# A change to a kernel

A Trainium2 kernel in raw Bass. Each change is traced through the code before it is run; then its result is given, and at the end why.

## The inputs

From the reference program:

~~~python
kernel_name = 'mk_prb_d1_jaxref_r8_5d4ddb'
_drawn_inputs = setup_inputs
def setup_inputs(seed: int=0):
    np.random.seed(seed)
    _w = jnp.asarray
    def _L0_attn_setup():
        import jax, jax.numpy as jnp
        import numpy as np
        B, S, D = (2, 256, 128)
        H, DH = (16, 64)
        SCALE = DH ** (-0.5)
        key = jax.random.key(seed)
        ks = jax.random.split(key, 5)
        def w(k, shape):
            return jax.random.normal(k, shape, dtype=jnp.float32) * 0.02
        return {'x': jax.random.normal(ks[0], (B, S, D), dtype=jnp.float32), 'Wq': w(ks[1], (D, H * DH)), 'Wk': w(ks[2], (D, H * DH)), 'Wv': w(ks[3], (D, H * DH)), 'Wo': w(ks[4], (H * DH, D)), 'bo': jnp.zeros((D,), dtype=jnp.float32)}
    _L0_attn_in = _L0_attn_setup()
    def _L0_ffn_setup():
        import jax, jax.numpy as jnp
        import numpy as np
        B, T, D, E = (4, 128, 128, 8)
        HD = 4 * D
        key = jax.random.key(seed)
        k1, k2, k3, k4 = jax.random.split(key, 4)
        std = 0.5 * D ** (-0.5)
        bound = 3.0 ** 0.5 * std
        x = jax.random.normal(k1, (B, T, D), dtype=jnp.float32)
        router_w = jax.random.normal(k2, (E, D), dtype=jnp.float32) * 0.02
        expert_fc = jax.random.uniform(k3, (E, D, HD), dtype=jnp.float32, minval=-bound, maxval=bound)
        expert_proj = jax.random.normal(k4, (E, D, HD), dtype=jnp.float32) * 0.02
        return {'x': x, 'router_w': router_w, 'expert_fc': expert_fc, 'expert_proj': expert_proj}
    _L0_ffn_in = _L0_ffn_setup()
    _d = {'L0_attn_x': _L0_attn_in['x'], 'L0_attn_Wq': _L0_attn_in['Wq'], 'L0_attn_Wk': _L0_attn_in['Wk'], 'L0_attn_Wv': _L0_attn_in['Wv'], 'L0_attn_Wo': _L0_attn_in['Wo'], 'L0_attn_bo': _L0_attn_in['bo'], 'L0_ffn_router_w': _L0_ffn_in['router_w'], 'L0_ffn_expert_fc': _L0_ffn_in['expert_fc'], 'L0_ffn_expert_proj': _L0_ffn_in['expert_proj']}
    _x0 = _d['L0_attn_x']
    _d['L0_attn_x'] = jax.random.normal(jax.random.fold_in(jax.random.key(seed), 1), (1, 2048, 128), dtype=_x0.dtype)
    del _x0
    return _d
def setup_inputs(seed=0):
    import zlib
    import numpy as np
    out = dict(_drawn_inputs(seed))
    spreads = {'L0_attn_bo': (0.0, 0.316)}
    factors = {'L0_attn_Wq': 8.0, 'L0_attn_Wk': 8.0, 'L0_attn_Wv': 8.0, 'L0_attn_Wo': 8.0}
    for name, (base, spread) in spreads.items():
        noise = np.random.default_rng([zlib.crc32(name.encode()), seed]).standard_normal(out[name].shape)
        drawn = base * np.exp(spread * noise) if base else spread * noise
        out[name] = jnp.asarray(drawn.astype(out[name].dtype))
    for name, factor in factors.items():
        out[name] = (out[name] * factor).astype(out[name].dtype)
    return out
~~~

## The kernel

This version passes the check below. Parts that the changes do not touch are left out, as marked.

~~~python
from contextlib import ExitStack
import numpy as np
import concourse.bass as bass
from concourse import mybir
F32 = mybir.dt.float32
F32R = mybir.dt.float32r
U32 = mybir.dt.uint32
I32 = mybir.dt.int32
ALU = mybir.AluOpType
ACT = mybir.ActivationFunctionType
AX = mybir.AxisListType
S, D, H, DH = 2048, 128, 16, 64
E, HD = 8, 512
P = 128
NT = S // P
QB = 512
JB = S // QB
TB = QB // P
PAIRS = H // 2
NB = PAIRS * JB
NC = HD // P
SCALE = DH ** -0.5
EPS = 1e-5
class Lin:
    def __init__(self, off, coef=0, i=None):
        self.off, self.coef, self.i = off, (coef if i is not None else 0), i
    def __add__(self, k):
        return Lin(self.off + k, self.coef, self.i)
    def __sub__(self, k):
        return self + (-k)
    def __floordiv__(self, k):
        assert self.coef % k == 0
        return Lin(self.off // k, self.coef // k, self.i)
    def __mod__(self, k):
        assert self.coef % k == 0
        return self.off % k
    def place(self, a, r=0):
        v = a * self.off + r
        return v if self.i is None else self.i * (a * self.coef) + v
    def times(self, a, r=0):
        assert self.i is None or a * self.off + r >= 1
        return self.place(a, r)
def wait(eng, sem, value):
    if isinstance(value, int) and value <= 0:
        return
    eng.wait_ge(sem, value)
# ... lines 47 to 49 left out
UNITS = 16
RING = 4
AT_DEN, AT_KV, AT_Q, AT_WO, AT_NM, AT_T = 2, (4, 10), 6, 8, 12, 13
# ... lines 53 to 59 left out
def layer(nc, x, wq, wk, wv, wo, bo, router_wT, fc, projT, out):
    with ExitStack() as ctx:
        def sb(name, shape, dt=F32):
            return ctx.enter_context(nc.sbuf_tensor(name, shape, dt))
        def sem(name):
            return ctx.enter_context(nc.semaphore(name))
        def bank(name, n=1):
            return ctx.enter_context(nc.psum_tensor(name, [P, n * QB], F32))
        Y = sb("Y", [P, NT, D])
        xT, xhi, xlo = sb("xT", [P, S]), sb("xhi", [P, S], F32R), sb("xlo", [P, S], F32R)
        ident, ones = sb("ident", [P, P]), sb("ones", [P, P])
        own = [slice(0, DH), slice(DH, P)]
        other = [slice(DH, P), slice(0, DH)]
        maxrow = [slice(DH, DH + 1), slice(0, 1)]
        K1, K2 = ([[sb(f"{n}_{k}{h}", [P, S], F32R) for h in range(2)] for k in range(2)] for n in ("K1", "K2"))
        Q1, Q2 = ([[sb(f"{n}_{k}{h}", [P, QB], F32R) for h in range(2)] for k in range(JB)] for n in ("Q1", "Q2"))
        V = [sb(f"V{k}", [P, NT, P]) for k in range(2)]
        qhi, qlo, khi, klo = (sb(n, [P, QB], F32R) for n in ("qhi", "qlo", "khi", "klo"))
        wraw = [sb(f"wraw{k}", [P, 3, P]) for k in range(2)]
        whi = [sb(f"whi{k}", [P, 2, P], F32R) for k in range(2)]
        wlo = [sb(f"wlo{k}", [P, 2, P], F32R) for k in range(2)]
        wo_s = [sb(f"wo{k}", [P, D]) for k in range(2)]
# ... lines 82 to 88 stand in the diff
        top, slot = sb("top", [P, NT]), sb("slot", [P, NT], U32)
        tiles_of, end, start_ = (sb(n_, [P, E]) for n_ in ("tiles_of", "end", "start"))
        past, owner, owner_i = sb("past", [P, TILES, E]), sb("owner", [P, TILES]), sb("owner_i", [P, TILES], I32)
        before_p, gate = sb("before_p", [P, P]), sb("gate", [P, E, NT])
        falling, tokens_in, tile_no, one_e = (
            sb(n_, [P, k]) for n_, k in (("falling", E), ("tokens_in", NT), ("tile_no", TILES), ("one_e", E)))
        tok, tokT, w1, w2 = sb("tok", [P, D]), sb("tokT", [P, P]), sb("w1", [P, HD]), sb("w2", [P, NC, D])
        up, hid, res = sb("up", [P, NC * P]), sb("hid", [P, NC * P]), sb("res", [P, D])
        sorted_x = nc.dram_tensor("sorted_x", (TILES * P, D), F32, kind="Internal").ap()
        sorted_y = nc.dram_tensor("sorted_y", (TILES * P, D), F32, kind="Internal").ap()
        osb, rd, on = sb("osb", [P, QB]), sb("rd", [P, QB]), sb("on", [P, QB])
        mx, nm = sb("mx", [P, 2, UNITS]), sb("nm", [P, 2, UNITS // 2])
        mrow = sb("mrow", [UNITS // 2, P], F32R)
        MB = [bank(f"MB{k}", 2) for k in range(2)]
        SB = [bank(f"SB{h}") for h in range(2)]
        OB, XB = bank("OB"), bank("XB")
        t_s, t_m, t_pv, t_q, t_k, t_v, t_den, t_wo, t_nm = (
            sem(f"t_{n}") for n in ("s", "m", "pv", "q", "k", "v", "den", "wo", "nm"))
        a_e, a_o, a_q, a_k, a_w, a_v, a_nm = (sem(f"a_{n}") for n in ("e", "o", "q", "k", "w", "v", "nm"))
        v_m, v_nm, v_q, v_k, v_w, v_a, v_rd, v_y = (
# ... lines 109 to 116 stand in the diff
            sem(n_) for n_ in ("d_tile", "t_tok", "t_up", "t_down", "a_tok", "a_up", "a_res", "g_hid", "d_res", "d_back", "v_back"))
        d_q, d_nm = ([sem(f"d_{n}{k}") for k in range(JB)] for n in ("q", "nm"))
        d_k, d_w, d_wo = ([sem(f"d_{n}{k}") for k in range(2)] for n in ("k", "w", "wo"))
        d_out = sem("d_out")
        QD, KD = 6 * 16, 6 * 16
        def unit(n, kt):
            g = UNITS + kt + LEAD
            return n + g // UNITS, g % UNITS
        def added(n, kt):
            return n.times(NT - 1, max(kt, 1))
        def kv_jobs(n):
            j = n % JB
            return [("k" if j < 2 else "v", n // JB + 1, 2 * (j % 2) + c) for c in range(2)]
        def schedule(eng, first, block, last):
            first()
            block(Lin(0))
            with eng.Fori(0, TURNS) as i:
                for b in range(1, LOOP + 1):
                    block(Lin(b, LOOP, i))
            for n in range(1 + LOOP * TURNS, NB):
                block(Lin(n))
            last()
        def before(n, limit):
            return n.i is not None or n.off < limit
        def q_ready(eng, m):
# ... lines 142 to 147 stand in the diff
            return a[:, j * TB:(j + 1) * TB, :]
        def over(a, n):
            return a.unsqueeze(2).to_broadcast([P, a.shape[1], n])
        def under(a, n):
            return a.unsqueeze(1).to_broadcast([P, n, a.shape[1]])
        def has_tile(n):
            return n.i is not None or 0 < n.off <= TILES
        with nc.Block() as block:
            @block.sync
            def _(sp):
                def load_w(pair):
                    k, cols = pair % 2, bass.ds(address(sp, pair.place(P)), P)
                    wait(sp, t_v, pair.times(JB, -JB))
                    for n, w in enumerate((wq, wk, wv)):
                        sp.dma_start(wraw[k][:, n, :], w[:, cols]).then_inc(d_w[k], 16)
                def load_wo(pair):
                    rows = bass.ds(address(sp, pair.place(P)), P)
                    if pair.i is not None or pair.off:
                        wait(sp, t_wo, pair.times(JB, 1 - JB))
                    sp.dma_start(wo_s[pair % 2][:, :], wo[rows, :]).then_inc(d_wo[pair % 2], 16)
                def copy(dst, src, s):
                    sp.dma_start(dst.bitcast(F32), src.bitcast(F32)).then_inc(s, 16)
                def spread_q(m):
                    k = m % JB
                    wait(sp, v_q, m.times(1, 1))
                    for h in range(2):
                        copy(Q1[k][h][own[h], :], qhi[own[h], :], d_q[k])
                        copy(Q2[k][h][own[h], :], qhi[own[h], :], d_q[k])
                        copy(Q1[k][h][other[h], :], qlo[own[h], :], d_q[k])
                def spread_k(pair, c):
                    k, q = pair % 2, slice(c * QB, (c + 1) * QB)
                    wait(sp, v_k, pair.times(JB, c + 1))
                    for h in range(2):
# ... lines 181 to 186 stand in the diff
                    wait(sp, g_c, 1)
                    for h in range(2):
                        copy(Q2[k][h][maxrow[h], :], mrow[h * TB:(h + 1) * TB, :], d_nm[k])
                def load_tile(r):
                    e = sp.value_load(owner_i[0:1, bass.ds(r.place(1), 1)], min_val=0, max_val=E - 1)
                    sp.dma_start(tok[:, :], sorted_x[bass.ds(r.place(P), P), :]).then_inc(d_tile, 16)
                    sp.dma_start(w1[:, :], fc[bass.ds(e, 1), :, :].rearrange("e d h -> d (e h)")).then_inc(d_tile, 16)
                    sp.dma_start(w2[:, :, :], projT[bass.ds(e, 1), :, :].rearrange("e (c p) d -> p (e c) d", p=P))\
                      .then_inc(d_tile, 16)
                def store_tile(r):
                    wait(sp, a_res, r.times(1, 1))
                    sp.dma_start(sorted_y[bass.ds(r.place(P), P), :], res[:, :]).then_inc(d_res, 16)
                def first():
                    xv = x.rearrange("o (t p) d -> p (o t) d", p=P)
                    for j in range(JB):
                        sp.dma_start(chunk(Y, j), chunk(xv, j)).then_inc(d_x[j], 16)
# ... lines 203 to 215 stand in the diff
                    pair = n // JB
                    if has_tile(n):
# ... lines 218 to 234 stand in the diff
                        place_max(n + 1)
                def last():
                    ov = out.rearrange("o (t p) d -> p (o t) d", p=P)
                    for j in range(JB):
                        sp.wait_ge(v_y, NB - JB + j + 1)
                        sp.dma_start(ov[:, j * TB:(j + 1) * TB, :], Y[:, j * TB:(j + 1) * TB, :]).then_inc(d_out, 16)
                    sp.wait_ge(d_out, 16 * JB)
                schedule(sp, first, one, last)
            @block.gpsimd
            def _(pool):
                def add(n, kt):
# ... lines 246 to 252 left out
                    pool.tensor_tensor(a[:, :], src[:, :], EX[1][kt % RING][:, :], ALU.add).then_inc(g_a, 1)
                def normalise(n):
                    wait(pool, v_rd, n.times(1, 1))
                    wait(pool, a_o, n.times(1, 1))
                    pool.tensor_tensor(on[:, :], osb[:, :], rd[:, :], ALU.mult).then_inc(g_on, 1)
                def square(r):
                    wait(pool, a_up, r.times(1, 1))
                    pool.tensor_tensor(hid[:, :], up[:, :], up[:, :], ALU.mult).then_inc(g_hid, 1)
                def indexed(k):
                    return bass.IndirectOffsetOnAxis(ap=slot[:, k:k + 1], axis=0)
                def sort_tokens(ks):
                    pool.wait_ge(v_slot, 1)
                    pool.wait_ge(d_res, 16)
                    for k in ks:
                        pool.indirect_dma_start(sorted_x, indexed(k), xn[:, k, :], None).then_inc(d_sort, 16)
                def fetch_results(ks):
                    pool.wait_ge(d_res, 16 * (TILES + 1))
                    pool.wait_ge(t_pv, NT * (NB - JB))
                    for k in ks:
                        pool.indirect_dma_start(V[0][:, k, :], None, sorted_y, indexed(k)).then_inc(d_back, 16)
                def first():
                    pool.memset(res[:, :], 0.0).then_inc(g_i, 1)
                    pool.memset(eps[:, :], EPS).then_inc(g_i, 1)
                    pool.memset(ident[:, :], 0.0).then_inc(g_i, 1)
                    pool.wait_ge(g_i, 3)
                    pool.affine_select(out=ident[:, :], in_=ident[:, :], compare_op=ALU.not_equal, fill=1.0,
                                       base=0, pattern=[[-1, P]], channel_multiplier=1).then_inc(g_i, 1)
                    pool.memset(ones[:, :], 1.0).then_inc(g_i, 1)
                    pool.wait_ge(g_i, 5)
# ... lines 282 to 286 left out
                    for a, n, step, base in ((falling, E, -1, E), (tokens_in, NT, P, 0), (tile_no, TILES, 1, 0)):
                        ins = pool.iota(a[:, :], [[step, n]], base=base, channel_multiplier=0,
                                        allow_small_or_imprecise_dtypes=True)
                    ins.then_inc(g_i, 1)
                    pool.wait_ge(g_i, 6)
                    ins = []
                    for h in range(2):
                        for k in range(2):
                            pool.memset(K2[k][h][other[h], :].bitcast(F32), 0.0)
                        for k in range(JB):
                            ins.append(pool.memset(Q2[k][h][other[h], :].bitcast(F32), 0.0))
                    ins[-1].then_inc(g_c, 1)
                    pool.wait_ge(g_c, 1)
                    for h in range(2):
                        for k in range(2):
                            ins = pool.memset(K2[k][h][maxrow[h], :].bitcast(F32), 1.0)
                    ins.then_inc(g_c, 1)
# ... lines 304 to 310 stand in the diff
                        add(n, kt)
                        if kt == 5 and not (n.i is None and n.off == 0):
                            normalise(n - 1)
                        if kt == AT_UP + 1 and has_tile(n):
                            square(n - 1)
                        if kt >= 8 and n.i is None and n.off == 0:
                            sort_tokens((2 * kt - NT, 2 * kt - NT + 1))
                        if n.i is None and n.off == NB - JB:
                            fetch_results((kt,) if kt > 1 else (0, 1))
                schedule(pool, first, one, lambda: normalise(Lin(NB - 1)))
            @block.scalar
            def _(act):
                def exps(n, kt):
                    for h in range(2):
# ... lines 325 to 329 left out
                        act.activation(EX[h][kt % RING][:, :], SB[h][:, :], ACT.Exp).then_inc(a_e, 1)
                def split_w(pair):
                    k = pair % 2
                    wait(act, d_w[k], (pair // 2).times(48, 48))
                    wait(act, t_q, pair.times(JB, -JB))
                    act.activation(whi[k][:, :, :], wraw[k][:, 0:2, :], ACT.Copy).then_inc(a_w, 1)
                def high_q(m, XB=XB):
                    wait(act, t_q, m.times(1, 1))
                    if before(m, 1) and m.i is None:
                        pass
                    else:
                        q_ready(act, m - 1)
                    act.activation(qhi[:, :], XB[:, :], ACT.Copy, scale=SCALE).then_inc(a_q, 1)
                def kv(kind, pair, c, XB=XB):
                    if kind == "k":
                        wait(act, t_k, pair.times(JB, c + 1))
                        if c:
                            wait(act, d_k[pair % 2], (pair // 2).times(JB * KD, c * KD))
                        elif not (pair.i is None and pair.off == 0):
                            k_ready(act, pair - 1)
                        act.activation(khi[:, :], XB[:, :], ACT.Copy).then_inc(a_k, 1)
                    else:
                        wait(act, t_v, pair.times(JB, c + 1))
                        wait(act, t_pv, pair.times(NT * JB, 1 - NT * JB))
                        act.activation(V[pair % 2][:, c * TB:(c + 1) * TB, :].rearrange("p t d -> p (t d)"), XB[:, :],
                                       ACT.Copy).then_inc(a_v, 1)
                def max_rows(m):
                    wait(act, t_nm, m.times(1, 1))
                    if not (m.i is None and m.off == 0):
                        old = m - 1
                        wait(act, d_nm[old % JB], (old // JB).times(32, 32))
                    act.activation(mrow[:, :], XB[0:UNITS // 2, 0:P], ACT.Copy).then_inc(a_nm, 1)
                def take_o(n):
# ... lines 363 to 381 stand in the diff
                def rectify(r):
                    wait(act, t_up, r.times(1, 1))
                    act.activation(up[:, :], XB[:, :], ACT.Relu).then_inc(a_up, 1)
                def take_result(r):
                    wait(act, t_down, r.times(1, 1))
# ... lines 387 to 401 stand in the diff
                            if kind == "v":
                                kv("v", Lin(0), c)
                            else:
                                high_q(Lin(c))
                    max_rows(Lin(0))
                def one(n):
                    for kt in range(NT):
# ... lines 409 to 416 left out
                        if kt == 0 and not (n.i is None and n.off == 0):
                            take_o(n - 1)
                        if kt == 1 and n % JB == 0 and before(n, NB - JB):
                            split_w(n // JB + 1)
                        if kt in AT_KV and before(n, NB - JB):
                            kv(*kv_jobs(n)[AT_KV.index(kt)])
                        if kt == AT_Q and before(n, NB - 3):
                            high_q(n + 3)
                        if kt == AT_T and before(n, NB - 1):
                            max_rows(n + 1)
# ... lines 427 to 435 stand in the diff
                    dve.tensor_reduce(nm[:, m % 2, :], mx[:, m % 2, :].rearrange("p (a b) -> p a b", b=2), AX.X,
                                      ALU.max, negate=True).then_inc(v_nm, 1)
                def add(n, kt):
                    a = acc[0][n % 2]
                    wait(dve, a_e, n.times(2 * NT, 2 * kt + 1))
                    if kt == 1:
                        src = EX[0][0]
                    else:
                        wait(dve, v_a, n.times(NT - 1, kt - 1))
                        src = a
                    dve.tensor_tensor(a[:, :], src[:, :], EX[0][kt % RING][:, :], ALU.add).then_inc(v_a, 1)
                def low_w(pair):
# ... lines 448 to 472 stand in the diff
                    ins.then_inc(v_r, 1)
                    dve.wait_ge(v_r, routed[0])
                def choose():
                    logit = XB[:, 0:NT * E].rearrange("p (t e) -> p e t", e=E)
                    by_tile = logit.rearrange("p e t -> p t e")
                    dve.wait_ge(t_lg, 1)
                    dve.wait_ge(g_i, 6)
                    step(dve.tensor_reduce(top[:, :], by_tile, AX.X, ALU.max))
                    step(dve.tensor_tensor(pick[:, :, :], logit, under(top[:, :], E), ALU.is_equal))
                    step(dve.tensor_tensor(pick[:, :, :], pick[:, :, :], over(falling[:, :], NT), ALU.mult))
                    step(dve.tensor_reduce(top[:, :], pick[:, :, :].rearrange("p e t -> p t e"), AX.X, ALU.max))
# ... lines 484 to 507 left out
                def take_back(j):
                    dve.wait_ge(d_back, 16 * NT)
                    dve.wait_ge(v_y, NB - JB)
                    dve.tensor_tensor(chunk(Y, j), chunk(Y, j), chunk(V[0], j), ALU.add).then_inc(v_back, 1)
                def low_q(m, XB=XB):
                    wait(dve, a_q, m.times(1, 1))
                    dve.scalar_tensor_tensor(out=qlo[:, :], in0=XB[:, :], scalar=SCALE, in1=qhi[:, :],
                                             op0=ALU.mult, op1=ALU.subtract).then_inc(v_q, 1)
                def low_k(pair, c, XB=XB):
                    wait(dve, a_k, pair.times(JB, c + 1))
                    dve.tensor_tensor(klo[:, :], XB[:, :], khi[:, :], ALU.subtract).then_inc(v_k, 1)
                def invert(n):
                    wait(dve, t_den, n.times(1, 1))
                    dve.reciprocal(rd[:, :], XB[:, :]).then_inc(v_rd, 1)
                def sum_up(n):
                    wait(dve, t_wo, n.times(1, 1))
                    if n.i is None and n.off == NB - JB:
                        dve.wait_ge(v_back, JB)
# ... lines 526 to 545 stand in the diff
                    for u in range(LEAD - 1):
                        maxima(Lin(1), u)
                def one(n):
                    start = n.i is None and n.off == 0
                    for kt in range(NT):
                        m, u = unit(n, kt - 1)
                        if before(m, NB):
                            maxima(m, u)
                        if kt > 1:
                            add(n, kt - 1)
                        if kt == 0 and not start:
                            add(n - 1, NT - 1)
# ... lines 558 to 561 left out
                        if kt in AT_KV and before(n, NB - JB):
                            kind, pair, c = kv_jobs(n)[AT_KV.index(kt)]
# ... lines 564 to 573 left out
                        if kt == AT_WO:
                            if start:
                                dve.wait_ge(g_y, JB)
                            else:
                                sum_up(n - 1)
                        if kt == AT_NM and before(n, NB - 1):
                            minus_max(n + 1)
                def last():
                    add(Lin(NB - 1), NT - 1)
                    invert(Lin(NB - 1))
                    sum_up(Lin(NB - 1))
                schedule(dve, first, one, last)
            @block.tensor
            def _(pe):
                freed = [None]
                def take_spare(sem_, value):
                    if freed[0]:
# ... lines 591 to 601 stand in the diff
                    pe.wait_ge(d_c, 32)
                    for k in range(NT):
                        mm = pe.matmul(XB[:, k * E:(k + 1) * E], xT[:, k * P:(k + 1) * P], rw[:, :], start=True, stop=True)
                    mm.then_inc(t_lg, 1)
                def ranks():
                    take_spare(v_mask, 2)
                    pe.wait_ge(g_i, 6)
# ... lines 609 to 612 left out
                def turn_tokens(r):
                    take_spare(a_tok, r.times(1, 1))
                    wait(pe, d_tile, r.times(48, 48))
                    pe.transpose(XB[:, 0:P], tok[:, :], ident[:, :]).then_inc(t_tok, 1)
                def expert_up(r):
                    take_spare(a_up, r.times(1, 1))
                    wait(pe, a_tok, r.times(1, 1))
                    for c in range(NC):
                        mm = pe.matmul(XB[:, c * P:(c + 1) * P], w1[:, c * P:(c + 1) * P], tokT[:, :], start=True, stop=True)
                    mm.then_inc(t_up, 1)
                def expert_down(r):
                    take_spare(a_res, r.times(1, 1))
                    wait(pe, g_hid, r.times(1, 1))
                    for c in range(NC):
                        mm = pe.matmul(XB[:, 0:D], hid[:, c * P:(c + 1) * P], w2[:, c, :], start=(c == 0), stop=(c == NC - 1))
                    mm.then_inc(t_down, 1)
                def scores(n, kt):
                    par, k, keys = (n // JB) % 2, n % JB, slice(kt * P, (kt + 1) * P)
                    for h in range(2):
                        wait(pe, a_e, n.times(2 * NT, 2 * kt + h - 1))
                        if kt == 0:
                            q_ready(pe, n)
                        pe.matmul(SB[h][:, :], K1[par][h][:, keys], Q1[k][h][:, :], start=True, stop=False)
                        if kt == 0 and h == 0:
# ... lines 637 to 652 stand in the diff
                    wait(pe, a_e, n.times(2 * NT, 2 * kt + 2))
                    if kt == 0:
                        wait(pe, a_o, n.times(1))
                        wait(pe, a_v, (n // JB).times(JB, JB))
                    for h in range(2):
                        mm = pe.matmul(OB[own[h], :], V[(n // JB) % 2][:, kt, own[h]], EX[h][kt % RING][:, :],
                                       start=(kt == 0), stop=(kt == NT - 1))
                    mm.then_inc(t_pv, 1)
                def split_product(w, par, c, XB):
                    q = slice(c * QB, (c + 1) * QB)
                    pe.matmul(XB[:, :], whi[par][:, w, :], xhi[:, q], start=True, stop=False)
                    pe.matmul(XB[:, :], wlo[par][:, w, :], xhi[:, q], start=False, stop=False)
                    return pe.matmul(XB[:, :], whi[par][:, w, :], xlo[:, q], start=False, stop=True)
                def make_q(m, bank=XB):
                    if bank is XB:
                        take_spare(v_q, m.times(1, 1))
                    wait(pe, v_w, (m // JB).times(1, 1))
                    split_product(0, (m // JB) % 2, m % JB, bank).then_inc(t_q, 1)
                def make_kv(kind, pair, c, bank=XB):
                    if kind == "k":
# ... lines 673 to 675 left out
                        split_product(1, pair % 2, c, bank).then_inc(t_k, 1)
                    else:
                        take_spare(a_v, pair.times(JB, c + 1))
                        wait(pe, d_w[pair % 2], (pair // 2).times(48, 48))
                        for k in range(TB):
                            tok = slice((c * TB + k) * P, (c * TB + k + 1) * P)
                            mm = pe.matmul(XB[:, k * P:(k + 1) * P], xT[:, tok], wraw[pair % 2][:, 2, :],
                                           start=True, stop=True)
                        mm.then_inc(t_v, 1)
                def denominators(n):
# ... lines 686 to 688 left out
                    for h in range(2):
                        mm = pe.matmul(XB[own[h], :], ones[:, 0:DH], acc[h][n % 2][:, :], start=True, stop=True)
                    mm.then_inc(t_den, 1)
                def project(n):
# ... lines 693 to 696 left out
                    for q in range(TB):
                        mm = pe.matmul(XB[:, q * P:(q + 1) * P], on[:, q * P:(q + 1) * P], wo_s[pair % 2][:, :],
                                       start=True, stop=True)
                    mm.then_inc(t_wo, 1)
                def turn_max(m):
                    take_spare(a_nm, m.times(1, 1))
                    wait(pe, v_nm, m.times(1, 1))
                    pe.transpose(XB[0:UNITS // 2, 0:P], nm[:, m % 2, :], ident[:, :]).then_inc(t_nm, 1)
                def first():
                    pe.wait_ge(g_i, 4)
                    for j in range(JB + 1):
                        if j < JB:
                            turn_x(j)
# ... lines 710 to 719 stand in the diff
                                make_kv("v", Lin(0), c)
                            else:
                                make_q(Lin(c))
                    turn_max(Lin(0))
                    for u in range(LEAD):
                        max_unit(Lin(1), u)
                def one(n):
                    start = n.i is None and n.off == 0
                    if n.i is not None and n.off == 1:
# ... lines 729 to 770 left out
def kernel(L0_attn_x, L0_attn_Wq, L0_attn_Wk, L0_attn_Wv, L0_attn_Wo, L0_attn_bo, L0_ffn_router_w, L0_ffn_expert_fc,
# ... lines 772 to 775 left out
    ins = {
# ... lines 777 to 780 left out
    ins = {n: np.ascontiguousarray(a) for n, a in ins.items()}
# ... lines 782 to 786 left out
~~~

## The check

Each version is built for the chip and then run in the instruction-level simulator with its race detector on. The run must end, and the outputs must be finite and agree with the reference within bounds. A version can fail by a data race, a semaphore race, a deadlock, NaN or inf, wrong values, a read of memory that it has not written, or a refusal by the build. The simulator fills memory that was never written with NaN and refuses most reads of bytes that still belong to an earlier tile.

## Change 1, to the kernel above

~~~diff
--- before.py
+++ after.py
@@ -82,7 +82,8 @@
         EX = [[sb(f"ex{h}{k}", [P, QB]) for k in range(RING)] for h in range(2)]
         acc = [[sb(f"acc{h}{k}", [P, QB]) for k in range(2)] for h in range(2)]
         xn = V[1]
-        mean, var, std, rstd = (sb(n_, [P, NT]) for n_ in ("mean", "var", "std", "rstd"))
+        total_x, minus_mean, var, std, rstd, shift = (
+            sb(n_, [P, NT]) for n_ in ("total_x", "minus_mean", "var", "std", "rstd", "shift"))
         bob, eps = sb("bob", [P, D]), sb("eps", [P, 1])
         rw = sb("rw", [P, E])
         pick, mask, total, cum, place = (sb(n_, [P, E, NT]) for n_ in ("pick", "mask", "total", "cum", "place"))
@@ -109,8 +110,9 @@
             sem(f"v_{n}") for n in ("m", "nm", "q", "k", "w", "a", "rd", "y"))
         g_a, g_on, g_c = sem("g_a"), sem("g_on"), sem("g_c")
         d_x, d_c = [sem(f"d_x{j}") for j in range(JB)], sem("d_c")
-        v_ln, v_xc, v_xn, a_sq, a_std, t_x, a_x, a_hi, v_lo, g_y, g_i = (
-            sem(n_) for n_ in ("v_ln", "v_xc", "v_xn", "a_sq", "a_std", "t_x", "a_x", "a_hi", "v_lo", "g_y", "g_i"))
+        v_ln, v_mean, v_rs, v_sh, a_xn, a_sq, a_std, t_x, a_x, a_hi, v_lo, g_y, g_i = (sem(n_) for n_ in (
+            "v_ln", "v_mean", "v_rs", "v_sh", "a_xn", "a_sq", "a_std", "t_x", "a_x", "a_hi", "v_lo", "g_y", "g_i"))
+        a_q0 = sem("a_q0")
         d_zero, t_lg, t_rk, v_r, v_mask, v_slot, v_own, d_sort = (
             sem(n_) for n_ in ("d_zero", "t_lg", "t_rk", "v_r", "v_mask", "v_slot", "v_own", "d_sort"))
         d_tile, t_tok, t_up, t_down, a_tok, a_up, a_res, g_hid, d_res, d_back, v_back = (
@@ -142,6 +144,8 @@
             wait(eng, d_q[m % JB], (m // JB).times(QD, QD))
         BETWEEN = {1: ("v", 0), 3: ("v", 1), 5: ("v", 2), 7: ("v", 3), 9: ("q", 1), 12: ("q", 2)}
         START = [SB[0], SB[1], OB, XB]
+        TX = [MB[j % 2][:, j // 2 * QB:(j // 2 + 1) * QB] for j in range(JB)]
+        ORDER = list(range(0, UNITS, 2)) + list(range(1, UNITS, 2))
         def k_ready(eng, pair):
             wait(eng, d_k[pair % 2], (pair // 2).times(JB * KD, JB * KD))
         def chunk(a, j):
@@ -181,6 +185,19 @@
                         copy(K1[k][h][own[h], q], khi[own[h], :], d_k[k])
                         copy(K1[k][h][other[h], q], khi[own[h], :], d_k[k])
                         copy(K2[k][h][own[h], q], klo[own[h], :], d_k[k])
+                def spread_k0(c):
+                    q = slice(c * QB, (c + 1) * QB)
+                    sp.wait_ge(a_k, c + 1)
+                    for h in range(2):
+                        copy(K1[0][h][other[h], q], K1[0][h][own[h], q], d_k[0])
+                    sp.wait_ge(v_k, c + 1)
+                    sp.sem_inc(d_k[0], KD - 32)
+                def spread_q0():
+                    sp.wait_ge(v_q, 1)
+                    for h in range(2):
+                        copy(Q1[0][h][other[h], :], qlo[own[h], :], d_q[0])
+                    sp.wait_ge(a_q0, 1)
+                    sp.sem_inc(d_q[0], QD - 32)
                 def place_max(m):
                     k = m % JB
                     wait(sp, a_nm, m.times(1, 1))
@@ -203,13 +220,15 @@
                     load_w(Lin(0))
                     sp.dma_start(rw[:, :], router_wT).then_inc(d_c, 16)
                     sp.dma_start(bob[:, :], bo.rearrange("(o d) -> o d", o=1).to_broadcast([P, D])).then_inc(d_c, 16)
+                    for c in range(JB):
+                        spread_k0(c)
+                        if c == 0:
+                            spread_q0()
                     load_w(Lin(1))
                     load_wo(Lin(0))
                     sp.wait_ge(g_i, 1)
                     sp.dma_start(sorted_x.rearrange("(r p) d -> p r d", p=P), under(res[:, :], TILES)).then_inc(d_res, 16)
-                    for c in range(JB):
-                        spread_k(Lin(0), c)
-                    for m in range(3):
+                    for m in (1, 2):
                         spread_q(Lin(m))
                     place_max(Lin(0))
                 def one(n):
@@ -218,17 +237,18 @@
                         sp.wait_ge(d_sort, 16 * NT)
                         sp.wait_ge(v_own, 1)
                         load_tile(n - 1)
-                    if before(n, NB - JB):
-                        for kind, p, c in kv_jobs(n):
-                            if kind == "k":
-                                spread_k(p, c)
                     if n % JB == 1:
                         if before(n, NB - 2 * JB):
                             load_w(pair + 2)
+                        if before(n, NB - JB):
+                            load_wo(pair + 1)
+                    spread = kv_jobs(n) if before(n, NB - JB) and n % JB < 2 else [None, None]
+                    if spread[0]:
+                        spread_k(*spread[0][1:])
                     if before(n, NB - 3):
                         spread_q(n + 3)
-                    if n % JB == 1 and before(n, NB - JB):
-                        load_wo(pair + 1)
+                    if spread[1]:
+                        spread_k(*spread[1][1:])
                     if has_tile(n):
                         store_tile(n - 1)
                     if before(n, NB - 1):
@@ -304,7 +324,7 @@
                     pool.wait_ge(g_c, 2)
                     pool.wait_ge(d_c, 32)
                     for j in range(JB):
-                        pool.wait_ge(v_xc, j + 1)
+                        pool.wait_ge(a_xn, j + 1)
                         pool.tensor_tensor(chunk(Y, j), chunk(Y, j), under(bob[:, :], TB), ALU.add).then_inc(g_y, 1)
                 def one(n):
                     for kt in range(1, NT):
@@ -363,19 +383,36 @@
                     wait(act, t_pv, n.times(NT, NT))
                     act.activation(osb[:, :], OB[:, :], ACT.Copy).then_inc(a_o, 1)
                 def root(j):
-                    act.wait_ge(v_xc, j + 1)
-                    act.wait_ge(g_i, 2)
+                    act.wait_ge(v_mean, j + 1)
                     for k in range(j * TB, (j + 1) * TB):
-                        ins = act.activation(EX[1][j][:, k % TB * D:(k % TB + 1) * D], xn[:, k, :], ACT.Square, accum_out=var[:, k:k + 1])
+                        ins = act.activation(EX[1][j][:, k % TB * D:(k % TB + 1) * D], Y[:, k, :], ACT.Square,
+                                             bias=minus_mean[:, k:k + 1], accum_out=var[:, k:k + 1])
                     ins.then_inc(a_sq, 1)
                     act.wait_ge(a_sq, j + 1)
                     c = slice(j * TB, (j + 1) * TB)
                     act.activation(std[:, c], var[:, c], ACT.Sqrt, bias=eps[:, 0:1], scale=1.0 / D).then_inc(a_std, 1)
+                def rows(j):
+                    act.wait_ge(v_sh, j + 1)
+                    for k in range(j * TB, (j + 1) * TB):
+                        ins = act.activation(xn[:, k, :], Y[:, k, :], ACT.Identity, bias=shift[:, k:k + 1],
+                                             scale=rstd[:, k:k + 1])
+                    ins.then_inc(a_xn, 1)
                 def turned(j):
                     q = slice(j * QB, (j + 1) * QB)
                     act.wait_ge(t_x, j + 1)
-                    act.activation(xhi[:, q], MB[j % 2][:, 0:QB], ACT.Copy).then_inc(a_hi, 1)
-                    act.activation(xT[:, q], MB[j % 2][:, 0:QB], ACT.Copy).then_inc(a_x, 1)
+                    act.activation(xhi[:, q], TX[j], ACT.Copy).then_inc(a_hi, 1)
+                    act.activation(xT[:, q], TX[j], ACT.Copy).then_inc(a_x, 1)
+                def high_k0(c):
+                    act.wait_ge(t_k, c + 1)
+                    for h in range(2):
+                        ins = act.activation(K1[0][h][own[h], c * QB:(c + 1) * QB], START[c][own[h], :], ACT.Copy)
+                    ins.then_inc(a_k, 1)
+                def high_q0():
+                    act.wait_ge(t_q, 1)
+                    for q, s_ in ((Q1, a_q), (Q2, a_q0)):
+                        for h in range(2):
+                            ins = act.activation(q[0][h][own[h], :], SB[0][own[h], :], ACT.Copy, scale=SCALE)
+                        ins.then_inc(s_, 1)
                 def copy_tokens(r):
                     wait(act, t_tok, r.times(1, 1))
                     act.activation(tokT[:, :], XB[:, 0:P], ACT.Copy).then_inc(a_tok, 1)
@@ -387,15 +424,21 @@
                     wait(act, d_res, r.times(16, 16))
                     act.activation(res[:, :], XB[:, 0:D], ACT.Copy).then_inc(a_res, 1)
                 def first():
-                    split_w(Lin(0))
-                    for j in range(JB + 2):
-                        if j < JB:
-                            root(j)
-                        if 1 <= j <= JB:
-                            turned(j - 1)
-                        if j >= 2:
-                            kv("k", Lin(0), j - 2, START[j - 2])
-                    high_q(Lin(0), SB[0])
+                    act.wait_ge(g_i, 2)
+                    act.activation(std[:, 0:1], eps[:, 0:1], ACT.Sqrt)
+                    for s_ in range(JB + 3):
+                        if s_ < JB:
+                            root(s_)
+                        if s_ == 1:
+                            split_w(Lin(0))
+                        if 1 <= s_ < JB + 1:
+                            rows(s_ - 1)
+                        if 2 <= s_ < JB + 2:
+                            turned(s_ - 2)
+                        if s_ >= 3:
+                            high_k0(s_ - 3)
+                            if s_ == 3:
+                                high_q0()
                     for u in range(UNITS):
                         if u in BETWEEN:
                             kind, c = BETWEEN[u]
@@ -427,9 +470,10 @@
                 schedule(act, first, one, lambda: take_o(Lin(NB - 1)))
             @block.vector
             def _(dve):
-                def maxima(m, u):
-                    wait(dve, t_m, m.times(UNITS, u + 1))
-                    dve.tensor_reduce(mx[:, m % 2, u:u + 1], MB[u % 2][:, :], AX.X, ALU.max).then_inc(v_m, 1)
+                def maxima(m, i, u=None):
+                    u = i if u is None else u
+                    wait(dve, t_m, m.times(UNITS, i + 1))
+                    dve.tensor_reduce(mx[:, m % 2, u:u + 1], MB[i % 2][:, :], AX.X, ALU.max).then_inc(v_m, 1)
                 def minus_max(m):
                     wait(dve, v_m, m.times(UNITS, UNITS))
                     wait(dve, t_nm, m.times(1, -1))
@@ -448,25 +492,34 @@
                     k = pair % 2
                     wait(dve, a_w, pair.times(1, 1))
                     dve.tensor_tensor(wlo[k][:, :, :], wraw[k][:, 0:2, :], whi[k][:, :, :], ALU.subtract).then_inc(v_w, 1)
-                def centre(j):
+                def means(j):
                     c = slice(j * TB, (j + 1) * TB)
                     dve.wait_ge(d_x[j], 16)
-                    dve.tensor_reduce(mean[:, c], chunk(Y, j), AX.X, ALU.add).then_inc(v_ln, 1)
-                    dve.wait_ge(v_ln, 2 * j + 1)
-                    dve.tensor_scalar(mean[:, c], mean[:, c], 1.0 / D, None, ALU.mult).then_inc(v_ln, 1)
-                    dve.wait_ge(v_ln, 2 * j + 2)
-                    dve.tensor_tensor(chunk(xn, j), chunk(Y, j), over(mean[:, c], D), ALU.subtract).then_inc(v_xc, 1)
-                def scale(j):
+                    dve.tensor_reduce(total_x[:, c], chunk(Y, j), AX.X, ALU.add).then_inc(v_ln, 1)
+                    dve.wait_ge(v_ln, j + 1)
+                    dve.tensor_scalar(minus_mean[:, c], total_x[:, c], -1.0 / D, None, ALU.mult).then_inc(v_mean, 1)
+                def scales(j):
                     c = slice(j * TB, (j + 1) * TB)
                     dve.wait_ge(a_std, j + 1)
-                    dve.reciprocal(rstd[:, c], std[:, c]).then_inc(v_xn, 1)
-                    dve.wait_ge(v_xn, 2 * j + 1)
-                    dve.tensor_tensor(chunk(xn, j), chunk(xn, j), over(rstd[:, c], D), ALU.mult).then_inc(v_xn, 1)
+                    dve.reciprocal(rstd[:, c], std[:, c]).then_inc(v_rs, 1)
+                    dve.wait_ge(v_rs, j + 1)
+                    dve.tensor_tensor(shift[:, c], minus_mean[:, c], rstd[:, c], ALU.mult).then_inc(v_sh, 1)
                 def low_x(j):
                     q = slice(j * QB, (j + 1) * QB)
                     dve.wait_ge(a_hi, j + 1)
-                    dve.wait_ge(a_x, j + 1)
-                    dve.tensor_tensor(xlo[:, q], xT[:, q], xhi[:, q], ALU.subtract).then_inc(v_lo, 1)
+                    dve.tensor_tensor(xlo[:, q], TX[j], xhi[:, q], ALU.subtract).then_inc(v_lo, 1)
+                def low_k0(c):
+                    q = slice(c * QB, (c + 1) * QB)
+                    dve.wait_ge(a_k, c + 1)
+                    for h in range(2):
+                        ins = dve.tensor_tensor(K2[0][h][own[h], q], START[c][own[h], :], K1[0][h][own[h], q], ALU.subtract)
+                    ins.then_inc(v_k, 1)
+                def low_q0():
+                    dve.wait_ge(a_q, 1)
+                    for h in range(2):
+                        ins = dve.scalar_tensor_tensor(out=qlo[own[h], :], in0=SB[0][own[h], :], scalar=SCALE,
+                                                       in1=Q1[0][h][own[h], :], op0=ALU.mult, op1=ALU.subtract)
+                    ins.then_inc(v_q, 1)
                 routed = [0]
                 def step(ins):
                     routed[0] += 1
@@ -526,20 +579,23 @@
                     y = Y[:, (n % JB) * TB:(n % JB + 1) * TB, :].rearrange("p t d -> p (t d)")
                     dve.tensor_tensor(y, XB[:, :], y, ALU.add).then_inc(v_y, 1)
                 def first():
-                    for j in range(JB + 3):
-                        if j < JB:
-                            centre(j)
-                        if 1 <= j <= JB:
-                            scale(j - 1)
-                        if j == 1:
+                    means(0)
+                    means(1)
+                    for s_ in range(1, JB + 3):
+                        if s_ < JB + 1:
+                            scales(s_ - 1)
+                        if s_ < JB - 1:
+                            means(s_ + 1)
+                        if s_ == 1:
                             low_w(Lin(0))
-                        if 2 <= j <= JB + 1:
-                            low_x(j - 2)
-                        if j >= 3:
-                            low_k(Lin(0), j - 3, START[j - 3])
-                    low_q(Lin(0), SB[0])
+                        if 2 <= s_ < JB + 2:
+                            low_x(s_ - 2)
+                        if s_ >= 3:
+                            low_k0(s_ - 3)
+                        if s_ == 3:
+                            low_q0()
                     for u in range(UNITS):
-                        maxima(Lin(0), u)
+                        maxima(Lin(0), u, ORDER[u])
                         if u in BETWEEN and BETWEEN[u][0] == "q":
                             low_q(Lin(BETWEEN[u][1]))
                     minus_max(Lin(0))
@@ -591,11 +647,9 @@
                         wait(pe, *freed[0])
                     freed[0] = (sem_, value)
                 def turn_x(j):
-                    pe.wait_ge(v_xn, 2 * j + 2)
-                    if j >= 2:
-                        pe.wait_ge(a_x, j - 1)
+                    pe.wait_ge(a_xn, j + 1)
                     for k in range(TB):
-                        mm = pe.transpose(MB[j % 2][:, k * P:(k + 1) * P], xn[:, j * TB + k, :], ident[:, :])
+                        mm = pe.transpose(TX[j][:, k * P:(k + 1) * P], xn[:, j * TB + k, :], ident[:, :])
                     mm.then_inc(t_x, 1)
                 def logits():
                     take_spare(v_mask, 1)
@@ -637,16 +691,18 @@
                             wait(pe, d_nm[k], (n // JB).times(32, 32))
                             wait(pe, g_c, 2)
                         pe.matmul(SB[h][:, :], K2[par][h][:, keys], Q2[k][h][:, :], start=False, stop=True).then_inc(t_s, 1)
-                def max_unit(m, u):
+                def max_unit(m, i, u=None):
+                    u = i if u is None else u
                     h, q, half = u // 8, u % 8 // 2, u % 2
                     par, k = (m // JB) % 2, m % JB
-                    wait(pe, v_m, m.times(UNITS, u - 1))
-                    if u == 0:
+                    wait(pe, v_m, m.times(UNITS, i - 1))
+                    if i == 0:
                         q_ready(pe, m)
-                        k_ready(pe, m // JB)
+                        if m.i is not None or m.off:
+                            k_ready(pe, m // JB)
                     for c in range(2):
                         keys = slice((2 * half + c) * QB, (2 * half + c + 1) * QB)
-                        mm = pe.matmul(MB[u % 2][:, c * QB:(c + 1) * QB], Q1[k][h][:, q * P:(q + 1) * P],
+                        mm = pe.matmul(MB[i % 2][:, c * QB:(c + 1) * QB], Q1[k][h][:, q * P:(q + 1) * P],
                                        K1[par][h][:, keys], start=True, stop=True)
                     mm.then_inc(t_m, 1)
                 def times_v(n, kt):
@@ -710,10 +766,16 @@
                         if j:
                             pe.wait_ge(v_lo, j)
                             make_kv("k", Lin(0), j - 1, START[j - 1])
-                    pe.wait_ge(v_k, 1)
-                    make_q(Lin(0), SB[0])
+                        if j == 2:
+                            pe.wait_ge(v_k, 1)
+                            make_q(Lin(0), SB[0])
+                    pe.wait_ge(a_x, JB)
                     for u in range(UNITS):
-                        max_unit(Lin(0), u)
+                        if u == 0:
+                            pe.wait_ge(d_k[0], 2 * KD)
+                        elif u == UNITS // 2:
+                            pe.wait_ge(d_k[0], JB * KD)
+                        max_unit(Lin(0), u, ORDER[u])
                         if u in BETWEEN:
                             kind, c = BETWEEN[u]
                             if kind == "v":
~~~

### Trace

1. The diff in order.
 - Statistics tiles become `total_x, minus_mean, var, std, rstd, shift`; semaphores `v_mean, v_rs, v_sh, a_xn, a_q0` are new.
 - `TX[j]` names MB[0] low, MB[1] low, MB[0] high, MB[1] high; `ORDER` is even units, then odd ones.
 - SP: `spread_k0` and `spread_q0` replace the first spreads, each with two copies and a `sem_inc`; the loop order of loads and spreads changes.
 - Pool: bias add waits on `a_xn`.
 - ACT: `root` reads Y with a bias, `rows` writes xn, `turned` reads TX, `high_k0`/`high_q0` write K1, Q1 and Q2 directly.
 - DVE: `maxima` gets a separate bank index; `means`, `scales`, `low_x` from PSUM, `low_k0`, `low_q0`.
 - PE: `turn_x` into TX, `max_unit` with separate bank index, earlier `make_q`, and waits `d_k[0]` at `2 * KD` and `JB * KD`.

2. Do the statistics have their bytes written first? `means(j)` waits `d_x[j]`, writes total_x, waits `v_ln >= j+1`, then writes minus_mean and raises `v_mean`. `root(j)` waits `v_mean >= j+1`, squares Y plus minus_mean, and waits `a_sq` before the Sqrt. `scales(j)` waits `a_std`, makes rstd, waits `v_rs`, makes shift, and `rows(j)` waits `v_sh`. Identity gives Y*rstd - mean*rstd. For j=0 and j=3 every count is j+1, so the values and orders agree. The early Sqrt writes std[:,0:1] from eps after `g_i >= 2`; root's Sqrt overwrites it on the same engine, behind the `a_sq` wait.

3. Does Pool alter Y while ACT still reads it? `pool.wait_ge(a_xn, j + 1)` follows the last `rows(j)`, and `root(j)` is earlier on ACT's strict FIFO. This is closed.

4. Do the TX transposes overwrite anything? The four TX slices are distinct banks, so the removed `a_x, j - 1` wait guarded nothing that remains. The first max unit writes MB[0] after `pe.wait_ge(a_x, JB)`, and PE has also waited `v_lo` up to 4 before the last K product, which covers DVE's reads.

5. `low_x(j)` now waits only `a_hi` and reads TX[j], while ACT's second copy reads TX[j] into xT. Likewise `low_q0` waits `a_q >= 1` and reads SB[0], while ACT's Q2 pair reads SB[0] before `a_q0`. Is this a hazard? The Trainium skill's PSUM page says two engines reading one bank and quadrant at once raise a collision, reads against reads included. Nothing orders these reads. Whether the simulator's detector counts two reads is not shown; no byte is written in either pair. The suspicion stays open as a bank conflict.

6. Are operands of pair 0 complete? `high_k0(c)` writes K1's own halves from START[c], raising `a_k`. `low_k0(c)` subtracts into K2's own halves after `a_k >= c+1`. SP copies K1 own to other after `a_k >= c+1`. The partition move is by DMA. `spread_q0` copies qlo's halves to Q1's other halves after `v_q >= 1`; qlo is next overwritten by `low_q(1)`, behind ACT's `q_ready` for m=0, that is `d_q[0] >= 96`. The two copies give 32 and `sem_inc(d_q[0], QD - 32)` gives 64. All 96 are needed, and the next increments for d_q[0] belong to m=4, so that wait is exact.

7. Now d_k[0]. Each `spread_k0(c)` gives two DMAs of 16 and an increment of `KD - 32` = 64, total 96. Over four chunks the total is 384. PE waits `d_k[0] >= 2 * KD` = 192 at u=0 and 384 at u=8.
 ORDER[0..7] = 0,2,...,14 has half = 0, so keys 0..1023, chunks 0 and 1. The 192 is meant to be the completion of those chunks.

8. Can other increments meet 192? SP enters chunk 2 after `a_k >= 3` and raises 64 after `v_k >= 3`. It never waits for d_k between chunks. ACT's `high_k0(c)` waits only `t_k >= c+1`, and DVE's `low_k0(c)` only `a_k`. PE makes the K products in `first()` after `v_lo`, before it reaches the d_k wait. So no engine holds chunk 2 or 3 until chunk 0 or 1's DMAs have completed.
 Example: four immediate increments give 4*64 = 256 on their own, already above 192, with none of the eight copies landed. A milder case is three increments, 192, again with no copy landed.

9. Was this ordering present before? The old `kv("k", Lin(0), c, ...)` had `wait(act, d_k[...], (pair // 2).times(JB * KD, c * KD))` for c > 0, so each chunk's six copies ended before the next began. `high_k0` has lost that wait, and intermediate values of d_k[0] no longer name particular chunks. Old PE code waited only the full 384 for pair 0.

10. Does DMA order rescue it? All eight copies are issued by SP. The Trainium skill's DMA page says completion is not FIFO per issuing engine and warns that two DMAs in flight sharing a semaphore can satisfy an earlier wait early. The `sem_inc` is moreover SP's own and does not wait for its chunk's copies. Does `pe.wait_ge(a_x, JB)` help? It orders ACT's xT copies, not SP's DMAs. On PE, BETWEEN work comes after u=0. Nothing closes it.
 The consequence is a read by `max_unit` of K1[0][h] other halves that can still be in flight. The 384 wait is sound, since all increments are needed.

11. Remaining places. `maxima(Lin(0), u, ORDER[u])` uses bank i%2 and column u, matching `max_unit`, so counts 1..16 and mx columns agree. In SP's loop, `spread_k` for n%JB = 0 and 1 goes either side of `spread_q(n+3)`; ACT's kv at kt 4 precedes high_q at 6 and kv at 10, so the new order matches production. `load_w`/`load_wo` move ahead of the spreads; load_wo waits for t_wo of earlier blocks, PE's side of which is partly left out.

12. Forecast. No missing write, bad operand or deadlock appears in the printed lines. Two weak points remain: the PSUM read pairs of step 5, which count only if reads against reads are checked, and the 192 wait of steps 7 to 10, which different increments can meet on any schedule because chunks 2 and 3 are not ordered after chunks 0 and 1. The second is definite in the ordering and is of the semaphore kind, with a data race as its consequence. The expectation is a semaphore race on `d_k[0]`.

Verdict before the run: it fails with a semaphore race (chance of passing: 13 in 100).

### Result

The version failed with a data race.

~~~text
PsumBankConflict: PSUM bank conflict (core 0): DVE READ(MB0) and the earlier Activation READ(MB0) both use PSUM bank 0, partitions 0-31, and nothing orders them: the earlier instruction is Activation instruction #27 and engine DVE is only synchronized with Activation instructions through #26.
Prior Instruction I-2153 : ACT Activation out=[dt.float32@xT_set:[[2048, 128], [1, 512]]] in=[dt.float32@MB0_set:[[1024, 128], [1, 512]], 0, 1, 0] func=ActivationFunctionType.Copy  update:S[a_x]++1
Current Instruction I-5615 : DVE TensorTensor wait:S[a_hi]>=1 out=[dt.float32r@xlo_set:[[2048, 128], [1, 512]]] in=[dt.float32@MB0_set:[[1024, 128], [1, 512]], dt.float32r@xhi_set:[[2048, 128], [1, 512]]] op=AluOpType.subtract  update:S[v_lo]++1
~~~

## Trying a fix

Step 5 found it: on MB0, bank 0, DVE's `low_x` subtract waits only `a_hi` >= 1, reaching Activation #26, while `xT` copy #27 raises `a_x`. `low_q0` needs `a_q0` likewise. Steps 7 to 10's `d_k[0]` race needs SP to wait 192 before chunk 2.

~~~diff
--- before.py
+++ after.py
@@ -188,4 +188,6 @@
                 def spread_k0(c):
                     q = slice(c * QB, (c + 1) * QB)
+                    if c == 2:
+                        sp.wait_ge(d_k[0], 2 * KD)
                     sp.wait_ge(a_k, c + 1)
                     for h in range(2):
@@ -508,4 +510,5 @@
                     q = slice(j * QB, (j + 1) * QB)
                     dve.wait_ge(a_hi, j + 1)
+                    dve.wait_ge(a_x, j + 1)
                     dve.tensor_tensor(xlo[:, q], TX[j], xhi[:, q], ALU.subtract).then_inc(v_lo, 1)
                 def low_k0(c):
@@ -517,4 +520,5 @@
                 def low_q0():
                     dve.wait_ge(a_q, 1)
+                    dve.wait_ge(a_q0, 1)
                     for h in range(2):
                         ins = dve.scalar_tensor_tensor(out=qlo[own[h], :], in0=SB[0][own[h], :], scalar=SCALE,
~~~

Both DVE reads now follow ACT's last read of the same bank. The SP wait counts every increment of chunks 0 and 1, so later ones follow them and PE's 192 is exact. No cycle appears: ACT raises `a_x` and `a_q0` without needing the waiting DVE instruction. The remaining risk is XB, reused at unit 1 after PE waits for 192 only; a left-out line likely makes PE wait for `v_k` there. Chance of passing: 83 in 100.

The patched version passed the check.

The run confirms that the three waits together clear the reported bank conflict; the patched version was not run on a chip. The patch cures that fault by ordering DVE's reads behind ACT's `xT` and Q2 copies of the same banks, and it also holds chunk 2's spread for 192. The `a_q0` and SP hunks were not tested alone. The forecast guessed at a left-out wait on `v_k` for XB. No further place to mend shows in the printed code.

## Why change 1 failed

The deciding rule, in the message and in the Trainium skill's PSUM page, is that two engines on one bank and quadrant must be ordered, reads included. In the passing kernel `low_x` waited both `a_hi` and `a_x` and read `xT`, so it did not read that bank, and `low_q` waited `a_q` from ACT's only copy of the Q product in its bank.

A chip's results would be harmed where the two reads overlap: the page reports ScalarE reads against VectorE reads raising the error on 20 of 20 executes, with wrong data mostly returned.

The trace in hindsight. Step 5 named the exact pair but left it open: "Whether the simulator's detector counts two reads is not shown". The page cited there says reads against reads collide, so the step should have closed as a fault. Step 12 then ranked it second, calling it conditional.

The order also stood in the code. `low_x(0)` comes before any K product, because PE waits `v_lo` before each `make_kv("k", ...)`. The `d_k[0]` wait comes only after all four products, so the bank conflict is met first.

The second fault, in steps 7 to 10, holds as reasoned, but no run showed it alone.

To carry over. When a change makes an engine read PSUM directly instead of an SBUF copy, list every other engine's access to that bank and quadrant, reads too. Check that the wait covers the last of those that come before the new read, rather than the first, and that those that come after it wait for it.
